# A change to a kernel

A Trainium2 kernel in raw Bass. Each change is traced through the code before it is run; then its result is given, and at the end why.

## The inputs

The reference program's inputs, by name, type and shape:

~~~text
x: float32 [2, 2048, 512]
ctx_1024: float32 [2, 128, 512]
mask_Bx1x1xS2_ik0: int32 [2, 1, 1, 128]
mask_1x1xSxS2_ik0: int32 [1, 1, 2048, 128]
g_xattn: float32 [1]
g_ffn: float32 [1]
L0_xattn_Wq: float32 [512, 512]
L0_xattn_bq: float32 [512]
L0_xattn_Wk: float32 [512, 512]
L0_xattn_bk: float32 [512]
L0_xattn_Wv: float32 [512, 512]
L0_xattn_bv: float32 [512]
L0_ffn_router: float32 [512, 8]
L0_ffn_experts_gate: float32 [8, 512, 256]
L0_ffn_experts_up: float32 [8, 512, 256]
L0_ffn_experts_down: float32 [8, 256, 512]
L0_ffn_shared_gate: float32 [512, 512]
L0_ffn_shared_up: float32 [512, 512]
L0_ffn_shared_down: float32 [512, 512]
~~~

## The kernel

This version passes the check below. Parts that the changes do not touch are left out, as marked.

~~~python
from contextlib import ExitStack
import concourse.bass as bass
import numpy as np
from concourse import mybir
F32, F16 = mybir.dt.float32, mybir.dt.float16
I32, U32 = mybir.dt.int32, mybir.dt.uint32
ALU = mybir.AluOpType
ACT = mybir.ActivationFunctionType
AX = mybir.AxisListType
P = 128
B, S, E = 2, 2048, 512
T = 128
H, D = 16, 32
NX, DX, DS, TOP = 8, 256, 512, 2
TOK = B * S
NT = TOK // P
EC = E // P
HG = H // EC
REGION = TOK
SLOTS = TOK * TOP // P + NX - 1
LISTS = (NX + 1) * REGION
EPS = 1e-5
MASKED = -1e30
LOWEST = -3e38
X_SCALE = 1024.0
W_TOP = 16384.0
H_TOP = 16384.0
TINY = 2.0 ** -100
SMALL = 2.0 ** -40
LO_UP = 2048.0
EXPONENT = 0x7F800000
def build(nc, x, ctx_t, pad, sub, gates, wq_t, wk_t, wv_t, bq, bk, bv, router, w_gu, w_down, s_gu, s_down, out):
# ... lines 33 to 35 left out
    HALF = NT // B
    x1_dram = nc.dram_tensor("x1_rows", [TOK, E], F32).ap()
    xn_dram = nc.dram_tensor("normed_rows", [TOK, E], F32).ap()
    xt_dram = nc.dram_tensor("normed_transposed", [NT, P, 2 * E], F16).ap()
    list_dram = nc.dram_tensor("token_of_row", [LISTS, 1], I32).ap()
    y_dram = nc.dram_tensor("expert_rows", [SLOTS * P, E], F32).ap()
    with ExitStack() as ctx:
        def sb(name, shape, dt=F32):
            return ctx.enter_context(nc.sbuf_tensor(name, shape, dt))
        def sems(names):
            return [ctx.enter_context(nc.semaphore(n)) for n in names.split()]
        bank = [ctx.enter_context(nc.psum_tensor(f"bank{i}", [P, 512], F32)) for i in range(8)]
        CH = 2048
        EXPERT_CHUNKS, SHARED_CHUNKS = NX * EC * 2 * DX // CH, EC * 2 * DS // CH
        CHUNKS = EXPERT_CHUNKS + SHARED_CHUNKS
        XD = DX // P * E
        DOWN_CHUNKS = NX * XD // CH
        ALL_CHUNKS = CHUNKS + DOWN_CHUNKS
        weights = sb("weights", [P, ALL_CHUNKS * CH])
        gu = weights[:, :].bitcast(F16)
        DOWN_AT = CHUNKS * 2 * CH
        def raw(i):
            return weights[:, bass.ds((i + 1) * CH, CH)]
        def halves(i):
            return [gu[:, bass.ds((2 * i + k) * CH, CH)] for k in range(2)]
        def by_expert(w):
            return w.rearrange("p (x n) -> p x n", n=XD)
        def down_halves(i):
            by_half = gu[:, 2 * i * CH:2 * (i + 1) * CH].rearrange("p (x a n) -> p x a n", a=2, n=XD)
            return by_half[:, :, 0], by_half[:, :, 1]
# ... lines 66 to 68 left out
        before = sb("before", [P, P], F16)
# ... lines 70 to 76 left out
        bk_s = sb("bk_s", [P, EC])
# ... lines 78 to 94 left out
        zeros_i = sb("zeros_i", [P, LISTS // P], I32)
        seen = sb("seen", [P, NX], F16)
        prob_all = sb("prob_all", [P, NT * TOP])
        row_list = sb("row_list", [P, NT * TOP])
        row_all = sb("row_all", [P, NT * TOP], U32)
        slot_row = sb("slot_row", [P, SLOTS], I32)
        slot_expert = sb("slot_expert", [P, SLOTS], I32)
        ARENA = 21 * 1024
        arena = sb("arena", [P, ARENA])
        top = [0]
        def carve(cols):
            top[0] += cols
            assert top[0] <= ARENA, top[0]
            return arena[:, top[0] - cols:top[0]]
        wq = carve(EC * E).bitcast(F16).rearrange("p (a n) -> p a n", a=2)
        kbd = carve(B * EC * HG * T).rearrange("p (b c n) -> p b c n", b=B, c=EC)
        vaug = carve(B * H * (D + 1)).rearrange("p (b h d) -> p b h d", b=B, h=H)
        score = [carve(H * T) for _ in range(2)]
        wk_s = score[0].rearrange("p (c n) -> p c n", c=EC)
        wv_s = score[1].rearrange("p (c n) -> p c n", c=EC)
        probs_t = [carve(HG * T) for _ in range(2)]
        x_in = [carve(E) for _ in range(2)]
        xn = [carve(E) for _ in range(2)]
        last_raw = arena[:, top[0] - 4 * E:top[0]]
        x_res = [carve(E) for _ in range(2)]
        x_hi, x_lo = carve(E // 2).bitcast(F16), carve(E // 2).bitcast(F16)
        q_t = [carve(E) for _ in range(2)]
        attn = carve(E)
        x1 = [carve(E) for _ in range(2)]
        xn2 = [carve(E) for _ in range(2)]
        x2t = [carve(E).bitcast(F16) for _ in range(2)]
# ... lines 126 to 150 left out
        SD = DS // P * E
        swd = carve(3 * SD // 2).bitcast(F16).rearrange("p (a n) -> p a n", a=3)
        id_in = [carve(1).bitcast(I32) for _ in range(4)]
        xg = [carve(E) for _ in range(4)]
        g_hi = [carve(E // 2).bitcast(F16) for _ in range(2)]
        g_lo = [carve(E // 2).bitcast(F16) for _ in range(2)]
        g_act = [carve(DX) for _ in range(2)]
        g_h = [carve(DX) for _ in range(2)]
        g_h_hi = [carve(DX // 2).bitcast(F16) for _ in range(2)]
        g_h_lo = [carve(DX // 2).bitcast(F16) for _ in range(2)]
        g_top = carve(1)
        g_size = [carve(1) for _ in range(4)]
        g_scale = [carve(1) for _ in range(2)]
        g_ht = carve(DX).bitcast(F16)
        g_y = [carve(E) for _ in range(2)]
        PASS2_END = top[0]
        SCORES_END = EC * E + B * EC * HG * T + B * H * (D + 1) + 2 * H * T
        PLAN = NX * NT + 3 * NX + NX * NX + 2 * SLOTS * NX + 2 * SLOTS + NT * TOP * NX
        top[0] = SCORES_END - PLAN
        assert top[0] >= PASS2_END
        reached = carve(NX * NT)
        n_tiles, upto, ahead = carve(NX), carve(NX), carve(NX)
        below = carve(NX * NX)
        passed = carve(SLOTS * NX)
        passed_n = carve(SLOTS * NX)
        expert_f, row_sf = carve(SLOTS), carve(SLOTS)
        later = carve(NT * TOP * (NX - 1))
        row_slots = carve(NT * TOP)
        swd_raw = carve(SD)
        top[0] = PASS2_END
        f_x = [carve(E).bitcast(F16) for _ in range(2)]
        f_x1 = [carve(E) for _ in range(2)]
# ... lines 183 to 199 left out
        const_set, pool_set, peak_set, peak_moved, diag_ready, scale_set, prep_hi, prep_lo, kv_mm, kv_set, gate_set, router_hi, router_lo = sems(
            "const_set pool_set peak_set peak_moved diag_ready scale_set prep_hi prep_lo kv_mm kv_set gate_set router_hi router_lo")
# ... lines 202 to 204 left out
        s_done, max_done, shift_done, exp_done, pt_done, pt_ready, av_done, neg_done = sems(
            "s_done max_done shift_done exp_done pt_done pt_ready av_done neg_done")
# ... lines 207 to 219 left out
        def tile(J, v, lag, deep=2, span=2):
            return span * J + (v - lag), span // deep * J + (v - lag) // deep, (v - lag) % deep
        def live(n, total):
            return not isinstance(n, int) or 0 <= n < total
        def need(eng, sem, value):
            if not isinstance(value, int) or value > 0:
                eng.wait_ge(sem, value)
        def hold(eng, passed_by, *waits):
            for sem, value in waits:
                need(eng, sem, value)
            if not all(isinstance(value, int) for _, value in waits):
                eng.sem_inc(passed_by, 1)
        def pipeline(eng, body, total, lag, span=2, beside=None, inside=None, head=0, start=0):
            head = max(head, lag + 2 + span - 1) // span
            def written_out(its):
                for it in its:
                    body(it // span, it % span)
                    if beside is not None:
                        beside(it)
            written_out(range(start, head * span))
            with eng.Fori(head, total // span) as J:
                for v in range(span):
                    body(J, v)
                    if inside is not None:
                        inside(J, v)
            written_out(range(total // span * span, total + lag))
        def group(n, k, of=EC):
            return n * of + k + 1
        RANK_AT = 64
        K_BANK = 2
        LAG1, LAG2, LAG3, SPAN2 = 8, 4, 4, 4
        SPLIT_STEP = 1
# ... lines 252 to 254 left out
        def found_at(it):
            k = it - PEAK_AT
            return peak_order[sum(peak_counts[:max(k, 0)]):sum(peak_counts[:max(k + 1, 0)])]
        SPLIT_J = HEAD1 // 2
        SPREAD_IT = HEAD1 - 1
        def split_beside(it):
            k = it - NT
            return range(CHUNKS + k * SPLIT_STEP, CHUNKS + min((k + 1) * SPLIT_STEP, DOWN_CHUNKS - 1)) if k >= 0 else []
        def down_raw(i):
            return raw(i) if i < ALL_CHUNKS - 1 else last_raw
# ... lines 265 to 267 left out
        def chunk_src(i):
            if i >= CHUNKS:
                return w_down_flat[:, (i - CHUNKS) * CH:(i - CHUNKS + 1) * CH]
            n = EXPERT_CHUNKS
            return w_gu_flat[:, i * CH:(i + 1) * CH] if i < n else s_gu_flat[:, (i - n) * CH:(i - n + 1) * CH]
# ... lines 273 to 275 left out
        def _(sp):
            sp.dma_start(wq_raw, wq_t.rearrange("p c n -> p (c n)")).then_inc(wq_in, 16)
            for dst, src in ((gate_raw[:, :], gates), (bq_s[:, :], bq), (bk_s[:, :], bk), (bv_s, bv),
                             (router_s[:, :, :], router), (pad_raw[:, :, :], pad)):
                sp.dma_start(dst, src).then_inc(small_in, 16)
            sp.dma_start(ctx_s, ctx_t).then_inc(kv_in, 16)
            sp.dma_start(wk_s, wk_t).then_inc(kv_in, 16)
            def body(J, v):
                n, j, u = tile(J, v, 6)
# ... lines 285 to 304 left out
            def beside(it):
                if it == 1:
                    sp.dma_start(wv_s, wv_t).then_inc(v_in, 16)
                if it == NT + 1:
                    sp.wait_ge(xt_done, NT)
                    sp.dma_start(last_raw, chunk_src(ALL_CHUNKS - 1)).then_inc(chunk_in[-1], 16)
            pipeline(sp, body, NT, LAG1, beside=beside, head=HEAD1)
            for u in range(2):
# ... lines 313 to 319 left out
            def body2(J, v):
                s, j, u = tile(J, v, 0, 4, SPAN2)
                if live(s, SLOTS):
                    need(sp, xg_here[u], 16 * j)
                    r = sp.value_load(slot_row[0:1, bass.ds(s, 1)], min_val=0, max_val=LISTS - P)
                    sp.dma_start(id_in[u], list_dram[bass.ds(r, P), :]).then_inc(id_here[u], 16)
            def body3(J, v):
                n, j, u = tile(J, v, 0)
                if live(n, NT):
                    need(sp, fu_done, n - 1)
                    sp.dma_start(f_x[u], xt_dram[bass.ds(n, 1)].rearrange("a p d -> (a p) d")).then_inc(f_x_here[u], 16)
                n, j, u = tile(J, v, 2)
                if live(n, NT):
                    need(sp, f_out_ready, n - 1)
                    sp.dma_start(f_x1[u], x1_dram[bass.ds(j * P + u * S, P), :]).then_inc(f_x1_here[u], 16)
            def beside2(it):
                if it == 3:
                    sp.wait_ge(prep_lo, 1 + ALL_CHUNKS)
                    sp.dma_start(swd_raw, s_down.rearrange("p c n -> p (c n)")).then_inc(swd_in, 16)
                if it >= SLOTS:
                    body3((it - SLOTS) // 2, (it - SLOTS) % 2)
# ... lines 341 to 343 left out
        def _(pool):
# ... lines 345 to 356 left out
            g.affine_select(out=before[:, :], in_=ones[:, :], compare_op=ALU.is_gt, fill=0.0, base=0,
                            pattern=[[1, P]], channel_multiplier=-1).then_inc(const_set, 1)
            g.iota(expert_no[:, :], [[1, NX]], base=0, channel_multiplier=0, allow_small_or_imprecise_dtypes=True).then_inc(const_set, 1)
            g.iota(region_at[:, :], [[REGION, NX]], base=0, channel_multiplier=0, allow_small_or_imprecise_dtypes=True).then_inc(const_set, 1)
            g.iota(token_no[:, :, :], [[P, HALF], [S, B]], base=0, channel_multiplier=1).then_inc(const_set, 1)
            g.iota(step_at[:, :], [[P, NT]], base=0, channel_multiplier=0, allow_small_or_imprecise_dtypes=True).then_inc(const_set, 1)
            g.iota(slot_no[:, :], [[1, SLOTS]], base=0, channel_multiplier=0, allow_small_or_imprecise_dtypes=True).then_inc(const_set, 1)
            g.iota(upto_e[:, :, :], [[1, NX], [-1, NX]], base=0, channel_multiplier=0, allow_small_or_imprecise_dtypes=True).then_inc(const_set, 1)
            pool.wait_ge(small_in, 96)
            pool.wait_ge(const_set, 8)
# ... lines 367 to 372 left out
            def body(J, v):
                def shift(k):
                    n, j, u = tile(J, v, 3)
                    if live(n, NT):
                        pool.wait_ge(max_done, group(n, k))
                        sc = score[u].rearrange("p (h t) -> p h t", h=H)[:, k * HG:(k + 1) * HG, :]
                        mx = peaks_of[u][:, k * HG:(k + 1) * HG].unsqueeze(2).to_broadcast([P, HG, T])
                        g.tensor_tensor(sc, sc, mx, ALU.subtract).then_inc(shift_done, 1)
# ... lines 381 to 390 left out
                if live(n, NT):
                    pool.wait_ge(mask_half, n + 1)
                    g.tensor_tensor(mask_bias[u], mask_bias[u], pad_bias[:, u, :], ALU.add).then_inc(mask_set, 1)
                shift(2)
                n, j, u = tile(J, v, 5)
                if live(n, NT):
                    hold(pool, pool_passed, (ln2_mv, n + 1))
                    g.tensor_scalar(norm2[u][:, 0:1], mv2[u][:, 1:2], EPS, None, ALU.add).then_inc(ln2_eps, 1)
                    pool.wait_ge(ln2_eps, n + 1)
                    g.tensor_tensor(norm2[u][:, 1:2], norm2[u][:, 0:1], half_power[:, :], ALU.pow).then_inc(ln2_std, 1)
                n, j, u = tile(J, v, 0)
                if live(n, NT):
                    hold(pool, pool_passed, (ln1_mv, n + 1))
                    g.tensor_scalar(norm[u][:, 0:1], mv[u][:, 1:2], EPS, None, ALU.add).then_inc(ln1_eps, 1)
                    pool.wait_ge(ln1_eps, n + 1)
                    g.tensor_tensor(norm[u][:, 1:2], norm[u][:, 0:1], half_power[:, :], ALU.pow).then_inc(ln1_std, 1)
# ... lines 407 to 419 left out
            def body2(J, v):
                s, j, u = tile(J, v, 0, 4, SPAN2)
                if live(s, SLOTS):
                    hold(pool, pool_passed, (gt_done, s - 3), (id_here[u], 16 * (j + 1)))
                    g.indirect_dma_start(xg[u], None, xn_dram, bass.IndirectOffsetOnAxis(ap=id_in[u], axis=0)).then_inc(xg_here[u], 16)
            def body3(J, v):
                n, j, u = tile(J, v, 1)
                if live(n, NT):
                    need(pool, f_y_here[u], 16 * TOP * j)
                    for k in range(TOP):
                        g.tensor_copy(f_idx[u][k], row_all[:, bass.ds(n * TOP + k, 1)]).then_inc(f_idx_ready, 1)
                    hold(pool, pool_passed, (f_idx_ready, n * TOP + TOP), (f_c2_done, n - 1))
                    for k in range(TOP):
                        g.indirect_dma_start(f_y[u][k], None, y_dram, bass.IndirectOffsetOnAxis(ap=f_idx[u][k], axis=0)).then_inc(f_y_here[u], 16)
            def beside2(it):
                if it == SLOTS + 1:
                    for u in range(2):
                        pool.wait_ge(y_out[u], 16 * ((SLOTS + 1 - u) // 2))
                if it >= SLOTS:
                    body3((it - SLOTS) // 2, (it - SLOTS) % 2)
# ... lines 440 to 442 left out
        def _(act):
# ... lines 444 to 448 left out
            act.wait_ge(scale_set, 1)
            a.activation(wq[:, 0, :], wq_raw, ACT.Copy, scale=w_scale[:, 0:1]).then_inc(prep_hi, 1)
            act.wait_ge(scale_set, 2)
            a.activation(router_w[:, 0], router_s[:, :, :], ACT.Copy, scale=w_scale[:, 4:5]).then_inc(router_hi, 1)
            def body(J, v):
# ... lines 454 to 458 left out
                def take_probs(k):
                    n, j, u = tile(J, v, 4)
                    if live(n, NT):
                        act.wait_ge(pt_done, group(n, k))
                        need(act, av_done, group(n, k - 2))
                        a.activation(probs_t[k % 2], bank[4 + k % 2][:, :], ACT.Copy).then_inc(pt_ready, 1)
                def exponent(k):
                    n, j, u = tile(J, v, 3)
                    if live(n, NT):
                        act.wait_ge(shift_done, group(n, k, EC - 1))
                        sc = score[u][:, k * HG * T:(k + 1) * HG * T]
                        a.activation(sc, sc, ACT.Exp).then_inc(exp_done, 1)
# ... lines 471 to 494 left out
                if live(n, NT):
                    act.wait_ge(neg_done, n + 1)
                    for h in range(H - HG, H):
                        sc = score[u][:, h * T:(h + 1) * T]
                        last = a.activation(sc, sc, ACT.Exp, bias=peaks_neg[:, h - H + HG:h - H + HG + 1])
                    last.then_inc(exp_done, 1)
                n, j, u = tile(J, v, 2)
                if live(n, NT):
                    act.wait_ge(q_done, n + 1)
                    need(act, s_done, group(n - 2, EC - 1))
                    for c in range(EC):
                        last = a.activation(q_t[u][:, c * P:(c + 1) * P], bank[0][:, c * P:(c + 1) * P], ACT.Identity,
                                            scale=w_back[:, 0:1], bias=bq_s[:, c:c + 1])
                    last.then_inc(q_ready, 1)
            def beside(it):
                for i in found_at(it + 2):
# ... lines 511 to 523 left out
            def down_high(i):
                act.wait_ge(prep_lo, i + 1)
                act.wait_ge(chunk_in[i], 32)
                a.activation(down_halves(i)[0], by_expert(down_raw(i)), ACT.Copy, scale=w_scale[:, 2:3]).then_inc(prep_hi, 1)
            def inside(J, v):
                if v != 0:
                    return
                i = J - SPLIT_J
                act.wait_ge(prep_lo, i + 1)
                a.activation(halves(i)[0], raw(i), ACT.Copy, scale=w_scale[:, 1:2]).then_inc(prep_hi, 1)
            pipeline(act, body, NT, LAG1, beside=beside, inside=inside, head=HEAD1)
            down_high(ALL_CHUNKS - 1)
# ... lines 536 to 562 left out
            def body3(J, v):
                n, j, u = tile(J, v, 2)
                if live(n, NT):
                    act.wait_ge(f_h_ready, n + 1)
                    need(act, fd_done, n - 1)
                    a.activation(f_h_hi[u], f_h[u], ACT.Copy, scale=1.0 / LO_UP).then_inc(f_h_hi_done, 1)
                n, j, u = tile(J, v, 4)
                if live(n, NT):
                    act.wait_ge(f_out_ready, n + 1)
                    act.dma_start(out_tiles[bass.ds(j + u * HALF, 1)].rearrange("a p d -> (a p) d"), f_out[u]).then_inc(f_out_done[u], 16)
                n, j, u = tile(J, v, 1)
                if live(n, NT):
                    act.wait_ge(fu_done, n + 1)
                    need(act, f_h_ready, n - 1)
                    a.activation(f_act[u], bank[2 + u][:, :], ACT.Silu, scale=w_back[:, 1:2]).then_inc(f_act_ready, 1)
            def beside2(it):
                if it == 4:
                    act.wait_ge(scale_set, 5)
                    a.activation(swd[:, 0, :], swd_raw, ACT.Copy, scale=w_scale[:, 3:4]).then_inc(prep_hi, 1)
                if it == 6:
                    act.wait_ge(prep_hi, 2 + ALL_CHUNKS)
                    a.activation(swd[:, 2, :], swd[:, 0, :], ACT.Copy, scale=1.0 / LO_UP).then_inc(prep_hi, 1)
                if it >= SLOTS:
                    body3((it - SLOTS) // 2, (it - SLOTS) % 2)
            pipeline(act, body2, SLOTS, LAG2, SPAN2, beside=beside2)
            pipeline(act, body3, NT, LAG3, start=LAG2)
            for u in range(2):
                act.wait_ge(f_out_done[u], 16 * HALF)
        @block.vector
        def _(dve):
            d = nc.vector
            d.memset(kbd, 0.0).then_inc(kv_set, 1)
            dve.wait_ge(pool_set, 6)
            d.memset(vaug[:, :, :, D:D + 1], 1.0)
            dve.wait_ge(wq_in, 16)
            d.tensor_reduce(peak[:, 0:1], wq_raw, AX.X, ALU.max, apply_absolute_value=True)
            dve.wait_ge(small_in, 96)
            d.tensor_reduce(peak[:, 19:20], router_s[:, :, :].rearrange("p c n -> p (c n)"), AX.X, ALU.max, apply_absolute_value=True).then_inc(peak_set, 1)
            scales, scaled = [0], [0]
            SPREAD_AT = 256
            def spread_peaks(b, k):
                dve.wait_ge(peak_moved, 2 * k - 1)
                d.tensor_reduce(peak_top[:, :], bank[b][:, 0:P], AX.X, ALU.max).then_inc(scale_step, 1)
                scales[0] += 1
                dve.wait_ge(scale_step, scales[0])
                d.tensor_scalar(peak_diag[:, :], ident[:, :], peak_top[:, :], None, ALU.mult).then_inc(diag_ready, 1)
                dve.wait_ge(peak_moved, 2 * k)
# ... lines 610 to 620 left out
                back = 1.0 / W_TOP if i in (2, 3) else 1.0 / (W_TOP * X_SCALE)
                d.tensor_scalar(w_back[:, i:i + 1], w_back[:, i:i + 1], back, None, ALU.mult)
                d.tensor_scalar(w_scale[:, i:i + 1], w_scale[:, i:i + 1], W_TOP, None, ALU.mult).then_inc(scale_set, 1)
                scaled[0] += 1
                dve.wait_ge(scale_set, scaled[0])
            spread_peaks(6, 1)
            scale_of(0, 6, 0)
            scale_of(4, 6, 19)
            def query_weights():
                dve.wait_ge(router_hi, 1)
                d.scalar_tensor_tensor(router_w[:, 1], router_s[:, :, :], w_scale[:, 4:5], router_w[:, 0], ALU.mult, ALU.subtract).then_inc(router_lo, 1)
                dve.wait_ge(prep_hi, 1)
                d.scalar_tensor_tensor(wq[:, 1, :], wq_raw, w_scale[:, 0:1], wq[:, 0, :], ALU.mult, ALU.subtract).then_inc(prep_lo, 1)
            def keys_and_values():
                dve.wait_ge(small_in, 96)
                dve.wait_ge(kv_set, 1)
                for c in range(EC):
                    dve.wait_ge(kv_mm, 1)
                    for h in range(HG):
                        rows = slice(h * D, (h + 1) * D)
                        last = d.tensor_scalar(kbd[rows, :, c, h * T:(h + 1) * T], bank[K_BANK + c][rows, 0:B * T].rearrange("p (b t) -> p b t", b=B),
                                               bk_s[rows, c:c + 1], float(D) ** -0.5, ALU.add, ALU.mult)
                last.then_inc(kv_set, 1)
                dve.wait_ge(kv_mm, 2)
                for b in range(B):
                    last = d.tensor_tensor(vaug[:, b, :, 0:D], bank[6 + b][:, :].rearrange("p (h d) -> p h d", h=H),
                                           bv_s.rearrange("p (h d) -> p h d", h=H), ALU.add)
                last.then_inc(kv_set, 1)
            dve.wait_ge(gate_set, 2)
            dve.wait_ge(const_set, 11)
            dve.wait_ge(seen_zero, 1)
            def body(J, v):
                def maxima(k):
                    n, j, u = tile(J, v, 3)
                    if live(n, NT):
                        hold(dve, dve_passed, (s_done, group(n, k)), (mask_set, n + 1), (pt_done, group(n - 2, k)))
                        for h in range(HG):
                            hh = k * HG + h
                            last = d.tensor_tensor_reduce(score[u][:, hh * T:(hh + 1) * T], bank[2 + k % 2][:, h * T:(h + 1) * T],
                                                          mask_bias[u], 1.0, LOWEST, ALU.add, ALU.max, peaks_of[u][:, hh:hh + 1])
                        last.then_inc(max_done, 1)
                hs = H // 2
                def normalise(half, lag):
                    n, j, u = tile(J, v, lag)
                    if live(n, NT):
                        av = bank[6 + half][:, 0:hs * (D + 1)].rearrange("p (h d) -> p h d", h=hs)
                        inv = inv_sum[:, half * hs:(half + 1) * hs]
                        dve.wait_ge(av_done, group(n, 2 * half + 1))
                        d.reciprocal(inv, av[:, :, D]).then_inc(inv_done[half], 1)
                        dve.wait_ge(inv_done[half], n + 1)
                        d.tensor_tensor(attn[:, half * hs * D:(half + 1) * hs * D].rearrange("p (h d) -> p h d", h=hs), av[:, :, 0:D],
                                        inv.unsqueeze(2).to_broadcast([P, hs, D]), ALU.mult).then_inc(attn_done[half], 1)
                n0, j0, u0 = tile(J, v, 0)
                n5, j5, u5 = tile(J, v, 5)
                n7, j7, u7 = tile(J, v, 7)
                n8, j8, u8 = tile(J, v, 8)
                n, j, u = tile(J, v, 6)
                if live(n, NT):
                    dve.wait_ge(ln2_std, n + 1)
                    need(dve, x2t_done, n - 1)
                    need(dve, xn2_out[u], 16 * j)
                    d.tensor_scalar(xn2[u], x1[u], mv2[u][:, 0:1], norm2[u][:, 1:2], ALU.subtract, ALU.mult).then_inc(xn2_ready, 1)
                n, j, u = tile(J, v, 2)
                if live(n, NT):
                    dve.wait_ge(hi_ready, n + 1)
                    d.scalar_tensor_tensor(x_lo, bank[0][:, :], X_SCALE, x_hi, ALU.mult, ALU.subtract).then_inc(lo_ready, 1)
                maxima(0)
                if live(n8, NT):
                    dve.wait_ge(rank_done, n8 + 1)
                    if live(n7, NT):
                        dve.wait_ge(logits_done, n7 + 1)
                    d.tensor_tensor(at_row, bank[1][:, RANK_AT:RANK_AT + NX], region_at[:, :], ALU.add).then_inc(at_row_done, 1)
                    d.tensor_tensor(seen[:, :], seen[:, :], chosen[u8], ALU.add).then_inc(seen_done, 1)
                if live(n7, NT):
                    dve.wait_ge(logits_done, n7 + 1)
                    d.tensor_reduce(logit_top, bank[1][:, 0:NX], AX.X, ALU.max, negate=True).then_inc(logit_max, 1)
                    dve.wait_ge(logit_max, n7 + 1)
                    d.tensor_scalar(logit_neg, logit_top, w_back[:, 4:5], None, ALU.mult).then_inc(logit_shift, 1)
                maxima(1)
                normalise(1, 5)
                if live(n5, NT):
                    dve.wait_ge(res_here[u5], 16 * (j5 + 1))
                    dve.wait_ge(attn_done[0], n5 + 1)
                    dve.wait_ge(attn_done[1], n5 + 1)
                    need(dve, x1_out[u5], 16 * j5)
                    d.scalar_tensor_tensor(x1[u5], attn, gate[:, 0:1], x_res[u5], ALU.mult, ALU.add).then_inc(x1_ready, 1)
                maxima(2)
                if live(n5, NT):
                    dve.wait_ge(x1_ready, n5 + 1)
                    d.bn_stats(stats2[u5], x1[u5]).then_inc(ln2_stats, 1)
                maxima(EC - 1)
                if live(n7, NT):
                    hold(dve, dve_passed, (r_exp_done, n7 + 1))
                    d.max(r_top, r_exp).then_inc(r_top_done, 1)
                    d.reciprocal(r_inv, r_sum).then_inc(r_inv_done, 1)
                n, j, u = tile(J, v, 3)
                if live(n, NT):
                    dve.wait_ge(max_done, group(n, EC - 1))
                    need(dve, exp_done, group(n - 1, EC - 1))
                    d.tensor_scalar(peaks_neg, peaks_of[u][:, H - HG:H], -1.0, None, ALU.mult).then_inc(neg_done, 1)
                if live(n5, NT):
                    hold(dve, dve_passed, (ln2_stats, n5 + 1))
# ... lines 723 to 726 left out
                if live(n8, NT):
                    dve.wait_ge(at_row_done, n8 + 1)
                    d.tensor_tensor_reduce(junk[0], at_row, first[u8], 1.0, 0.0, ALU.mult, ALU.add, row_f[:, 0:1])
                    d.tensor_tensor_reduce(junk[1], at_row, second[u8], 1.0, 0.0, ALU.mult, ALU.add, row_f[:, 1:2]).then_inc(row_f_done, 1)
                if live(n7, NT):
                    dve.wait_ge(r_idx_done, n7 + 1)
# ... lines 733 to 736 left out
                    dve.wait_ge(first_done, n7 + 1)
                    d.tensor_tensor(chosen[u7], first[u7], second[u7], ALU.add).then_inc(chosen_done, 1)
                n, j, u = tile(J, v, 6)
                if live(n, NT):
# ... lines 741 to 754 left out
            def beside(it):
                def largest(i, w):
                    dve.wait_ge(chunk_in[i], 16)
                    d.tensor_reduce(peak[:, 1 + i:2 + i], w, AX.X, ALU.max, apply_absolute_value=True).then_inc(peak_step, 1)
                if it == 0:
                    query_weights()
# ... lines 761 to 764 left out
                if it == PEAK_AT + len(peak_counts) - 1:
                    dve.wait_ge(peak_step, ALL_CHUNKS)
                    d.tensor_reduce(peak[:, 16:17], peak[:, 1:1 + CHUNKS], AX.X, ALU.max)
                    d.tensor_reduce(peak[:, 17:18], peak[:, 1 + CHUNKS:1 + ALL_CHUNKS], AX.X, ALU.max).then_inc(peak_set, 1)
                if it == SPREAD_IT:
                    spread_peaks(0, 2)
# ... lines 771 to 774 left out
            def down_low(i):
                hi, lo = down_halves(i)
                dve.wait_ge(prep_hi, i + 2)
                d.scalar_tensor_tensor(lo, by_expert(down_raw(i)), w_scale[:, 2:3], hi, ALU.mult, ALU.subtract).then_inc(prep_lo, 1)
            def inside(J, v):
                if v != 1:
                    return
                i = J - SPLIT_J
                hi, lo = halves(i)
                dve.wait_ge(prep_hi, i + 2)
                d.scalar_tensor_tensor(lo, raw(i), w_scale[:, 1:2], hi, ALU.mult, ALU.subtract).then_inc(prep_lo, 1)
            pipeline(dve, body, NT, LAG1, beside=beside, inside=inside, head=HEAD1)
            d.drain().then_inc(pass1_over, 1)
            steps = [0]
            def link(ins):
                steps[0] += 1
                ins.then_inc(plan_step, 1)
                dve.wait_ge(plan_step, steps[0])
# ... lines 793 to 821 left out
            def body2(J, v):
# ... lines 823 to 840 left out
                if live(s, SLOTS):
# ... lines 842 to 844 left out
                    dve.wait_ge(g_h_ready, s + 1)
                    d.tensor_reduce(g_top, g_h[u], AX.X, ALU.max, apply_absolute_value=True).then_inc(g_top_done, 1)
                    dve.wait_ge(g_top_done, s + 1)
                    d.tensor_scalar(size, g_top, TINY, 1.0 / H_TOP, ALU.max, ALU.mult).then_inc(g_size_done, 1)
                    dve.wait_ge(g_size_done, s + 1)
                    d.reciprocal(g_scale[u], size).then_inc(g_scale_done, 1)
            def body3(J, v):
                n, j, u = tile(J, v, 2)
                if live(n, NT):
                    dve.wait_ge(f_h_hi_done, n + 1)
                    d.scalar_tensor_tensor(f_h_lo[u], f_h_hi[u], -LO_UP, f_h[u], ALU.mult, ALU.add).then_inc(f_h_lo_done, 1)
                n, j, u = tile(J, v, 3)
                if live(n, NT):
                    dve.wait_ge(f_y_here[u], 16 * TOP * (j + 1))
                    d.tensor_scalar(f_c0, f_y[u][0], prob_all[:, bass.ds(n * TOP, 1)], None, ALU.mult).then_inc(f_c0_done, 1)
                    dve.wait_ge(fd_done, n + 1)
                    dve.wait_ge(f_c0_done, n + 1)
                    d.scalar_tensor_tensor(f_c1, bank[6 + u][:, :], f_back[:, :], f_c0, ALU.mult, ALU.add).then_inc(f_c1_done, 1)
                    dve.wait_ge(f_c1_done, n + 1)
                    d.scalar_tensor_tensor(f_c2, f_y[u][1], prob_all[:, bass.ds(n * TOP + 1, 1)], f_c1, ALU.mult, ALU.add).then_inc(f_c2_done, 1)
                    dve.wait_ge(f_c2_done, n + 1)
                    dve.wait_ge(f_x1_here[u], 16 * (j + 1))
                    need(dve, f_out_done[u], 16 * j)
                    d.scalar_tensor_tensor(f_out[u], f_c2, gate[:, 1:2], f_x1[u], ALU.mult, ALU.add).then_inc(f_out_ready, 1)
                n, j, u = tile(J, v, 1)
                if live(n, NT):
                    dve.wait_ge(f_act_ready, n + 1)
                    need(dve, f_h_lo_done, n - 1)
                    d.scalar_tensor_tensor(f_h[u], bank[4 + u][:, :], h_scale[:, :], f_act[u], ALU.mult, ALU.mult).then_inc(f_h_ready, 1)
            def beside2(it):
                if it == 1:
                    dve.wait_ge(swd_in, 16)
                    d.tensor_reduce(peak[:, 18:19], swd_raw, AX.X, ALU.max, apply_absolute_value=True).then_inc(peak_set, 1)
                if it == 2:
                    spread_peaks(4, 3)
# ... lines 880 to 883 left out
                if it == 5:
                    dve.wait_ge(prep_hi, 2 + ALL_CHUNKS)
                    d.scalar_tensor_tensor(swd[:, 1, :], swd_raw, w_scale[:, 3:4], swd[:, 0, :], ALU.mult, ALU.subtract).then_inc(prep_lo, 1)
                if it >= SLOTS:
                    body3((it - SLOTS) // 2, (it - SLOTS) % 2)
# ... lines 889 to 891 left out
        def _(pe):
            t = nc.tensor
            def transposes(dst, src, count):
                for c in range(count):
                    last = t.transpose(dst[:, c * P:(c + 1) * P], src[:, c * P:(c + 1) * P],
                                       (ident16 if src.dtype == F16 else ident)[:, :])
                return last
            def split_product(dst, hi, lo, w_hi, w_lo, chunks=EC):
                for c in range(chunks):
                    rows = slice(c * P, (c + 1) * P)
                    t.matmul(dst, hi[:, rows], w_hi(c), start=(c == 0), stop=False)
                    t.matmul(dst, hi[:, rows], w_lo(c), start=False, stop=False)
                    last = t.matmul(dst, lo[:, rows], w_hi(c), start=False, stop=(c == chunks - 1))
                return last
            def turn_peaks(b, k):
                pe.wait_ge(peak_set, k)
                t.transpose(bank[b][:, 0:P], peak[:, :], ident[:, :]).then_inc(peak_moved, 1)
                pe.wait_ge(diag_ready, k)
                t.matmul(bank[b][:, 256:256 + P], ones_f[:, :], peak_diag[:, :], start=True, stop=True).then_inc(peak_moved, 1)
            pe.wait_ge(const_set, 1)
            pe.wait_ge(pool_set, 6)
            turn_peaks(6, 1)
            pe.wait_ge(kv_in, 32)
            for co in range(EC):
                for ci in range(EC):
                    last = t.matmul(bank[K_BANK + co][:, 0:B * T], wk_s[:, ci, co * P:(co + 1) * P], ctx_s[:, ci, :],
                                    start=(ci == 0), stop=(ci == EC - 1))
            last.then_inc(kv_mm, 1)
            def values():
                pe.wait_ge(v_in, 16)
                for b in range(B):
                    for ci in range(EC):
                        last = t.matmul(bank[6 + b][:, :], ctx_s[:, ci, b * T:(b + 1) * T], wv_s[:, ci, :],
                                        start=(ci == 0), stop=(ci == EC - 1))
                last.then_inc(kv_mm, 1)
            def body(J, v):
                n, j, u = tile(J, v, 2)
                if live(n, NT):
                    pe.wait_ge(xn_ready, n + 1)
                    need(pe, q_ready, n)
                    transposes(bank[0], xn[u], EC).then_inc(xt_done, 1)
                def scores(k):
                    n, j, u = tile(J, v, 3)
                    if live(n, NT):
                        pe.wait_ge(q_ready, n + 1)
                        need(pe, max_done, group(n, k - 2))
                        if it_is_first(n, k):
                            pe.wait_ge(kv_set, 2)
                        t.matmul(bank[2 + k % 2][:, :], q_t[u][:, k * P:(k + 1) * P], kbd[:, u, k, :],
                                 start=True, stop=True).then_inc(s_done, 1)
                def turn_probs(k):
                    n, j, u = tile(J, v, 4)
                    if live(n, NT):
                        pe.wait_ge(exp_done, group(n, k))
                        need(pe, pt_ready, group(n, k - 2))
                        transposes(bank[4 + k % 2], score[u][:, k * HG * T:(k + 1) * HG * T], HG).then_inc(pt_done, 1)
                def mix_values(k):
                    n, j, u = tile(J, v, 4)
                    if live(n, NT):
                        pe.wait_ge(pt_ready, group(n, k))
                        half = k // 2
                        if it_is_first(n, k):
                            pe.wait_ge(kv_set, 3)
                        need(pe, attn_done[half], n)
                        for h in range(HG):
                            at = (k % 2 * HG + h) * (D + 1)
                            last = t.matmul(bank[6 + half][:, at:at + D + 1], probs_t[k % 2][:, h * P:(h + 1) * P],
                                            vaug[:, u, k * HG + h, :], start=True, stop=True)
                        last.then_inc(av_done, 1)
                def queries(chunks):
                    n, j, u = tile(J, v, 2)
                    if live(n, NT):
                        pe.wait_ge(lo_ready, n + 1)
                        if it_is_first(n, chunks[0]):
                            pe.wait_ge(prep_lo, 1)
                        for co in chunks:
                            dst = bank[0][:, co * P:(co + 1) * P]
                            for ci in range(EC):
                                at = ci * E + co * P
                                xs = slice(ci * P, (ci + 1) * P)
                                t.matmul(dst, wq[:, 0, at:at + P], x_hi[:, xs], start=(ci == 0), stop=False)
                                t.matmul(dst, wq[:, 0, at:at + P], x_lo[:, xs], start=False, stop=False)
                                last = t.matmul(dst, wq[:, 1, at:at + P], x_hi[:, xs], start=False, stop=(ci == EC - 1))
                        if chunks[-1] == EC - 1:
                            last.then_inc(q_done, 1)
                turn_probs(0)
                turn_probs(1)
                scores(0)
                scores(1)
                mix_values(0)
                scores(2)
                mix_values(1)
                scores(3)
                turn_probs(2)
                turn_probs(3)
                n, j, u = tile(J, v, 6)
                if live(n, NT):
                    pe.wait_ge(xn2_ready, n + 1)
                    need(pe, r_exp_done, n)
                    need(pe, at_row_done, n - 1)
                    transposes(bank[1], xn2[u], EC).then_inc(x2t_done, 1)
                queries((0, 1))
                queries((2, 3))
                mix_values(2)
                mix_values(3)
                n6, j6, u6 = tile(J, v, 6)
                if live(n6, NT):
                    pe.wait_ge(x2t_ready, n6 + 1)
                n, j, u = tile(J, v, 7)
                if live(n, NT):
# ... lines 1002 to 1004 left out
                    t.matmul(ranks, before[:, :], chosen[u], start=True, stop=False)
                    t.matmul(ranks, ones[:, :], seen[:, :], start=False, stop=True).then_inc(rank_done, 1)
                if live(n6, NT):
                    if it_is_first(n6, 0):
                        pe.wait_ge(router_lo, 1)
                    last = split_product(bank[1][:, 0:NX], x2t[u6][:, 0:E], x2t[u6][:, E:2 * E],
                                         lambda c: router_w[:, 0, c, :], lambda c: router_w[:, 1, c, :])
                    last.then_inc(logits_done, 1)
            def it_is_first(n, k):
                return isinstance(n, int) and n == 0 and k == 0
            def beside(it):
                if it == 2:
                    values()
                if it == SPREAD_IT:
                    pe.wait_ge(q_ready, it - 1)
                    turn_peaks(0, 2)
                    pe.wait_ge(scale_set, 4)
            pipeline(pe, body, NT, LAG1, beside=beside, head=HEAD1)
            pe.wait_ge(seen_done, NT)
            pe.wait_ge(q_ready, NT)
            t.matmul(bank[0][:, 0:NX], ones[:, :], seen[:, :], start=True, stop=True).then_inc(counts_done, 1)
            t.drain().then_inc(pass1_over, 1)
            pe.wait_ge(pass1_over, 5)
            pe.wait_ge(prep_lo, 1 + CHUNKS)
            pe.wait_ge(plan_ready, 2)
            def body2(J, v):
# ... lines 1031 to 1052 left out
                if live(s, SLOTS):
# ... lines 1054 to 1056 left out
                    if isinstance(s, int) and s == 0:
                        pe.wait_ge(prep_lo, 1 + ALL_CHUNKS)
                    split_product(bank[6 + u][:, :], g_ht[:, 0:DX], g_ht[:, DX:2 * DX],
                                  lambda c: gu[:, bass.ds(e * (2 * XD) + (DOWN_AT + c * E), E)],
                                  lambda c: gu[:, bass.ds(e * (2 * XD) + (DOWN_AT + XD + c * E), E)], DX // P).then_inc(gd_done, 1)
            def shared(c, part, half, dc):
                at = (2 * c + part) * DS + dc * P
                return gu[:, bass.ds((2 * (EXPERT_CHUNKS + at // CH) + half) * CH + at % CH, P)]
            def body3(J, v):
                n, j, u = tile(J, v, 1)
                if live(n, NT):
                    pe.wait_ge(f_x_here[u], 16 * (j + 1))
                    need(pe, f_h_ready, n - 1)
                    for part in range(2):
                        for dc in range(DS // P):
                            dst = bank[2 + 2 * part + u][:, dc * P:(dc + 1) * P]
                            for c in range(EC):
                                x_hi_c, x_lo_c = f_x[u][:, c * P:(c + 1) * P], f_x[u][:, E + c * P:E + (c + 1) * P]
                                t.matmul(dst, shared(c, part, 0, dc), x_hi_c, start=(c == 0), stop=False)
                                t.matmul(dst, shared(c, part, 0, dc), x_lo_c, start=False, stop=False)
                                last = t.matmul(dst, shared(c, part, 1, dc), x_hi_c, start=False, stop=(c == EC - 1))
                    last.then_inc(fu_done, 1)
                n, j, u = tile(J, v, 2)
                if live(n, NT):
                    pe.wait_ge(f_h_lo_done, n + 1)
                    need(pe, f_out_ready, n - 1)
                    for c in range(DS // P):
                        hi, lo = f_h_hi[u][:, c * P:(c + 1) * P], f_h_lo[u][:, c * P:(c + 1) * P]
                        w_hi, w_lo, w_small = (swd[:, k, c * E:(c + 1) * E] for k in range(3))
                        t.matmul(bank[6 + u][:, :], hi, w_hi, start=(c == 0), stop=False)
                        t.matmul(bank[6 + u][:, :], hi, w_lo, start=False, stop=False)
                        last = t.matmul(bank[6 + u][:, :], lo, w_small, start=False, stop=(c == DS // P - 1))
                    last.then_inc(fd_done, 1)
            def beside2(it):
                if it == 2:
                    turn_peaks(4, 3)
                if it == SLOTS + 1:
                    pe.wait_ge(g_h_ready, SLOTS)
                if it == SLOTS + 2:
                    pe.wait_ge(g_ht_ready, SLOTS)
                if it == SLOTS + 3:
                    pe.wait_ge(g_y_ready, SLOTS)
                    pe.wait_ge(prep_lo, 2 + ALL_CHUNKS)
                    pe.wait_ge(prep_hi, 3 + ALL_CHUNKS)
                if it >= SLOTS:
                    body3((it - SLOTS) // 2, (it - SLOTS) % 2)
            pipeline(pe, body2, SLOTS, LAG2, SPAN2, beside=beside2)
            pipeline(pe, body3, NT, LAG3, start=LAG2)
def kernel(**inputs):
    import concourse.bacc as bacc
    from concourse.bass_utils import run_bass_kernel_spmd
    got = {k: np.asarray(v) for k, v in inputs.items()}
    def rows(w, *lead):
        w = w.reshape(*w.shape[:-2], w.shape[-2] // P, P, w.shape[-1])
        return np.ascontiguousarray(np.moveaxis(w, -2, 0))
    def cols(b):
        return np.ascontiguousarray(b.reshape(EC, P).T)
    gate_up = np.concatenate([got["L0_ffn_experts_gate"], got["L0_ffn_experts_up"]], axis=-1)
    shared_gate_up = np.concatenate([got["L0_ffn_shared_gate"], got["L0_ffn_shared_up"]], axis=-1)
    arrays = {
        "x": got["x"],
        "ctx_t": rows(got["ctx_1024"].reshape(B * T, E).T),
        "pad": np.broadcast_to(got["mask_Bx1x1xS2_ik0"].reshape(1, B, T), (P, B, T)),
        "sub": got["mask_1x1xSxS2_ik0"],
        "gates": np.broadcast_to(np.concatenate([got["g_xattn"], got["g_ffn"]]).reshape(1, 2), (P, 2)),
        "wq_t": rows(got["L0_xattn_Wq"].T),
        "wk_t": rows(got["L0_xattn_Wk"].T),
        "wv_t": rows(got["L0_xattn_Wv"].T),
        "bq": cols(got["L0_xattn_bq"]),
        "bk": cols(got["L0_xattn_bk"]),
        "bv": np.broadcast_to(got["L0_xattn_bv"].reshape(1, E), (P, E)),
        "router": rows(got["L0_ffn_router"]),
        "w_gu": rows(gate_up),
        "w_down": rows(got["L0_ffn_experts_down"]),
        "s_gu": rows(shared_gate_up),
        "s_down": rows(got["L0_ffn_shared_down"]),
    }
    arrays = {f"in_{k}": np.ascontiguousarray(v) for k, v in arrays.items()}
    nc = bacc.Bacc("TRN2", target_bir_lowering=False, num_devices=1)
    args = [nc.dram_tensor(k, v.shape, mybir.dt.from_np(v.dtype), kind="ExternalInput").ap() for k, v in arrays.items()]
    out = nc.dram_tensor("out", (B, S, E), F32, kind="ExternalOutput").ap()
    build(nc, *args, out)
    r = run_bass_kernel_spmd(nc, [arrays], core_ids=[0])
    return r.results[0]["out"]
~~~

## The check

Each version is built for the chip and then run in the instruction-level simulator with its race detector on. The run must end, and the outputs must be finite and agree with the reference within bounds. A version can fail by a data race, a semaphore race, a deadlock, NaN or inf, wrong values, a read of memory that it has not written, or a refusal by the build. The simulator fills memory that was never written with NaN and refuses most reads of bytes that still belong to an earlier tile. The race detector takes semaphore waits and drains, with what follows from them, as order. Queue order serves between TensorE's matmuls and transposes, except in the row-tile case below; on another engine it does not order a compute instruction's write after an earlier compute instruction's read, whatever the distance. It also counts as data races, when nothing orders them, two engines on one PSUM bank and 32-partition quadrant, reads included; two matmuls from different row tiles of one tiling mode into one bank and quadrant; and two Pool instructions in which different Q7 cores both read or both write the same 16 partitions, the cores being counted from each operand's start partition. A wait on an engine's compute instruction covers its earlier compute instructions. Most reads of SBUF or PSUM bytes last written under another tensor's name are refused, padding included.

## Change 1, to the kernel above

~~~diff
--- before.py
+++ after.py
@@ -107,7 +107,8 @@
             assert top[0] <= ARENA, top[0]
             return arena[:, top[0] - cols:top[0]]
         wq = carve(EC * E).bitcast(F16).rearrange("p (a n) -> p a n", a=2)
-        kbd = carve(B * EC * HG * T).rearrange("p (b c n) -> p b c n", b=B, c=EC)
+        k_t = carve(B * EC * T).rearrange("p (c b t) -> p c b t", b=B, c=EC)
+        carve((HG - 1) * B * EC * T)
         vaug = carve(B * H * (D + 1)).rearrange("p (b h d) -> p b h d", b=B, h=H)
         score = [carve(H * T) for _ in range(2)]
         wk_s = score[0].rearrange("p (c n) -> p c n", c=EC)
@@ -164,7 +165,7 @@
         g_ht = carve(DX).bitcast(F16)
         g_y = [carve(E) for _ in range(2)]
         PASS2_END = top[0]
-        SCORES_END = EC * E + B * EC * HG * T + B * H * (D + 1) + 2 * H * T
+        SCORES_END = EC * E + HG * B * EC * T + B * H * (D + 1) + 2 * H * T
         PLAN = NX * NT + 3 * NX + NX * NX + 2 * SLOTS * NX + 2 * SLOTS + NT * TOP * NX
         top[0] = SCORES_END - PLAN
         assert top[0] >= PASS2_END
@@ -591,7 +592,6 @@
         @block.vector
         def _(dve):
             d = nc.vector
-            d.memset(kbd, 0.0).then_inc(kv_set, 1)
             dve.wait_ge(pool_set, 6)
             d.memset(vaug[:, :, :, D:D + 1], 1.0)
             dve.wait_ge(wq_in, 16)
@@ -633,13 +633,10 @@
                 d.scalar_tensor_tensor(wq[:, 1, :], wq_raw, w_scale[:, 0:1], wq[:, 0, :], ALU.mult, ALU.subtract).then_inc(prep_lo, 1)
             def keys_and_values():
                 dve.wait_ge(small_in, 96)
-                dve.wait_ge(kv_set, 1)
+                dve.wait_ge(kv_mm, 1)
                 for c in range(EC):
-                    dve.wait_ge(kv_mm, 1)
-                    for h in range(HG):
-                        rows = slice(h * D, (h + 1) * D)
-                        last = d.tensor_scalar(kbd[rows, :, c, h * T:(h + 1) * T], bank[K_BANK + c][rows, 0:B * T].rearrange("p (b t) -> p b t", b=B),
-                                               bk_s[rows, c:c + 1], float(D) ** -0.5, ALU.add, ALU.mult)
+                    last = d.tensor_scalar(k_t[:, c], bank[K_BANK + c][:, 0:B * T].rearrange("p (b t) -> p b t", b=B),
+                                           bk_s[:, c:c + 1], float(D) ** -0.5, ALU.add, ALU.mult)
                 last.then_inc(kv_set, 1)
                 dve.wait_ge(kv_mm, 2)
                 for b in range(B):
@@ -685,6 +682,7 @@
                     dve.wait_ge(hi_ready, n + 1)
                     d.scalar_tensor_tensor(x_lo, bank[0][:, :], X_SCALE, x_hi, ALU.mult, ALU.subtract).then_inc(lo_ready, 1)
                 maxima(0)
+                maxima(1)
                 if live(n8, NT):
                     dve.wait_ge(rank_done, n8 + 1)
                     if live(n7, NT):
@@ -696,7 +694,6 @@
                     d.tensor_reduce(logit_top, bank[1][:, 0:NX], AX.X, ALU.max, negate=True).then_inc(logit_max, 1)
                     dve.wait_ge(logit_max, n7 + 1)
                     d.tensor_scalar(logit_neg, logit_top, w_back[:, 4:5], None, ALU.mult).then_inc(logit_shift, 1)
-                maxima(1)
                 normalise(1, 5)
                 if live(n5, NT):
                     dve.wait_ge(res_here[u5], 16 * (j5 + 1))
@@ -934,11 +931,16 @@
                     n, j, u = tile(J, v, 3)
                     if live(n, NT):
                         pe.wait_ge(q_ready, n + 1)
-                        need(pe, max_done, group(n, k - 2))
+                        need(pe, max_done, group(n, k - 1))
                         if it_is_first(n, k):
-                            pe.wait_ge(kv_set, 2)
-                        t.matmul(bank[2 + k % 2][:, :], q_t[u][:, k * P:(k + 1) * P], kbd[:, u, k, :],
-                                 start=True, stop=True).then_inc(s_done, 1)
+                            pe.wait_ge(kv_set, 1)
+                        for c in range(EC):
+                            for g in (k, k + 1):
+                                rows = slice(g * D, (g + 1) * D)
+                                mm = t.matmul(bank[2 + g % 2][:, c * T:(c + 1) * T], q_t[u][rows, c * P:(c + 1) * P],
+                                              k_t[rows, c, u, :], start=True, stop=True)
+                                if c == EC - 1:
+                                    mm.then_inc(s_done, 1)
                 def turn_probs(k):
                     n, j, u = tile(J, v, 4)
                     if live(n, NT):
@@ -951,7 +953,7 @@
                         pe.wait_ge(pt_ready, group(n, k))
                         half = k // 2
                         if it_is_first(n, k):
-                            pe.wait_ge(kv_set, 3)
+                            pe.wait_ge(kv_set, 2)
                         need(pe, attn_done[half], n)
                         for h in range(HG):
                             at = (k % 2 * HG + h) * (D + 1)
@@ -977,12 +979,10 @@
                 turn_probs(0)
                 turn_probs(1)
                 scores(0)
-                scores(1)
                 mix_values(0)
+                mix_values(1)
+                turn_probs(2)
                 scores(2)
-                mix_values(1)
-                scores(3)
-                turn_probs(2)
                 turn_probs(3)
                 n, j, u = tile(J, v, 6)
                 if live(n, NT):
@@ -1094,10 +1094,10 @@
                     pe.wait_ge(g_h_ready, SLOTS)
                 if it == SLOTS + 2:
                     pe.wait_ge(g_ht_ready, SLOTS)
+                    pe.wait_ge(prep_lo, 2 + ALL_CHUNKS)
+                    pe.wait_ge(prep_hi, 3 + ALL_CHUNKS)
                 if it == SLOTS + 3:
                     pe.wait_ge(g_y_ready, SLOTS)
-                    pe.wait_ge(prep_lo, 2 + ALL_CHUNKS)
-                    pe.wait_ge(prep_hi, 3 + ALL_CHUNKS)
                 if it >= SLOTS:
                     body3((it - SLOTS) // 2, (it - SLOTS) % 2)
             pipeline(pe, body2, SLOTS, LAG2, SPAN2, beside=beside2)
@@ -1109,6 +1109,8 @@
     def rows(w, *lead):
         w = w.reshape(*w.shape[:-2], w.shape[-2] // P, P, w.shape[-1])
         return np.ascontiguousarray(np.moveaxis(w, -2, 0))
+    def by_row_group(w):
+        return np.moveaxis(w.reshape(*w.shape[:-1], HG, H // HG, D), -3, -2).reshape(w.shape)
     def cols(b):
         return np.ascontiguousarray(b.reshape(EC, P).T)
     gate_up = np.concatenate([got["L0_ffn_experts_gate"], got["L0_ffn_experts_up"]], axis=-1)
@@ -1119,11 +1121,11 @@
         "pad": np.broadcast_to(got["mask_Bx1x1xS2_ik0"].reshape(1, B, T), (P, B, T)),
         "sub": got["mask_1x1xSxS2_ik0"],
         "gates": np.broadcast_to(np.concatenate([got["g_xattn"], got["g_ffn"]]).reshape(1, 2), (P, 2)),
-        "wq_t": rows(got["L0_xattn_Wq"].T),
-        "wk_t": rows(got["L0_xattn_Wk"].T),
+        "wq_t": rows(by_row_group(got["L0_xattn_Wq"].T)),
+        "wk_t": rows(by_row_group(got["L0_xattn_Wk"].T)),
         "wv_t": rows(got["L0_xattn_Wv"].T),
-        "bq": cols(got["L0_xattn_bq"]),
-        "bk": cols(got["L0_xattn_bk"]),
+        "bq": cols(by_row_group(got["L0_xattn_bq"])),
+        "bk": cols(by_row_group(got["L0_xattn_bk"])),
         "bv": np.broadcast_to(got["L0_xattn_bv"].reshape(1, E), (P, E)),
         "router": rows(got["L0_ffn_router"]),
         "w_gu": rows(gate_up),
~~~

### Trace

1. Hunks in order.
 - `kbd` (4096 columns) becomes `k_t`, `carve(B * EC * T)`, plus an unnamed carve.
 - `SCORES_END` is rewritten.
 - The DVE `memset(kbd)` with its `kv_set` increment goes.
 - `keys_and_values` writes `k_t` from banks 2-5.
 - DVE `maxima(1)` moves up beside `maxima(0)`.
 - `scores(k)` serves groups k and k+1 with 32-row operands into banks 2 and 3. Its `max_done` and `kv_set` values change.
 - `mix_values` waits for `kv_set` 2.
 - PE's call order changes.
 - Two tail waits move to `SLOTS + 2`.
 - The host permutes the columns of Wq, Wk, bq and bk.

2. Space. B*EC*T = 2*4*128 = 1024 and (HG-1)*1024 = 3072, together 4096. The old carve was 2*4*4*128 = 4096. `vaug` and all later offsets stay put, and `SCORES_END` has the same value. The 3072 spare columns get no zeros now; no printed pass-1 name addresses them, and later carves have their own names and writers.

3. Does the head order still match? The output index is h*32+d with h = 4a+b. `reshape(..., HG, H // HG, D)` followed by `moveaxis(-3, -2)` puts it at b*128 + a*32 + d. So chunk c = b, row group g = a, and h = 4g+c. `scores` writes group g, chunk c to `bank[2 + g % 2][:, c * T:(c + 1) * T]`. `maxima(k)` reads `bank[2 + k % 2][:, h * T:...]` as head `k * HG + h`. With k = g and h = c they are equal. Example: head 9 is g=2, c=1, bank 2, columns 128-255. V is not permuted, and `mix_values` indexes `vaug[:, u, k * HG + h, :]` in the original order. bq and bk take the same permutation as their weights.

4. Who writes `k_t`? Four `tensor_scalar` instructions cover all 128 partitions, each c, both b and all t. Source columns `0:B*T` are ordered b then t, as is `k_t[:, c]`. Bias `bk_s[:, c:c+1]` is per partition and the scale D^-0.5 is kept. The read `k_t[rows, c, u, :]` takes batch u, as `kbd[:, u, k, :]` did. The old zero blocks contributed nothing to the product, so 32-row contraction gives the same score.

5. `kv_set` counts. With the memset gone, keys give 1 and values give 2. PE waits 1 before n=0 scores and 2 before the first `mix_values`. The ones in `vaug` are written by an earlier DVE `memset`, which the wait for 2 covers. The keys' reads of banks 2-5 finish before count 1, so the n=0 scores into banks 2 and 3 are behind them. Banks 4 and 5 get probabilities only after `exp_done`, which itself follows scores. The one `kv_mm` wait ahead of the loop replaces four identical ones, and the dropped `kv_set` wait ordered only the memset.

6. Operand legality. `q_t[u][rows, c*P:...]` is 32 partitions by 128 and starts at 0, 32, 64 or 96; `k_t[rows, c, u, :]` starts at the same partition. The Trainium skill, on TensorE, allows those four row positions, matching the operands' start partitions. Output is 128 fp32 columns inside one bank. Each matmul has `start=True, stop=True`; clearing bits across the bank leaves earlier columns' data, and nothing accumulates.

7. Can two row tiles meet in one bank? The Trainium skill's PSUM page says different row tiles must not write one bank and quadrant together.
 - In `scores(0)`, g=0 writes only bank 2 and g=1 only bank 3.
 - In `scores(2)`, g=2 takes bank 2 and g=3 bank 3. So tile 0 must finish before tile 2 in bank 2.
 - `need(pe, max_done, group(n, k - 1))` for k=2 gives 4n+2. Both `maxima(0)` and `maxima(1)` are done, each having waited `s_done` 4n+1 or 4n+2.
 - For k=0 the value is 4n: all four maxima of tile n-1. With n=0 it is 0 and skipped; no row tile came earlier.
 - Middle trip n=10: waits 40 then 42. Last n=31: 124 then 126.
 Row tiles are ordered through DVE.

8. `s_done` counts. At c=3 the g=k matmul increments, then g=k+1: 4n+1, 4n+2, then 4n+3, 4n+4. Does DVE read bank 2 while PE still works? After 4n+1 only g=1, c=3 remains, into bank 3. `maxima(1)` waits for that one. Then PE may not touch banks 2 or 3 until 4n+2 maxima. ACT's rewrite of `q_t[u]` waits `s_done` for group 3 of n-2, which is the last matmul of that tile. No pair overlaps.

9. Does moved `maxima(1)` lose a wait? It holds its own `s_done`, `mask_set` and `pt_done` for n-2, so the score and peak buffers are free. The lag-8 and lag-7 work now follows it; those need `rank_done` and `logits_done` from earlier PE iterations. No reader needed them before group 1.

10. Can PE and DVE cycle? PE stands at `scores(2)` waiting 4n+2. DVE reaches `maxima(1)` after `hi_ready`, whose `xt_done` comes from PE's first transpose of the trip. `maxima(0)` and `maxima(1)` need only `scores(0)`, already issued, and `pt_done` of n-2. That closes. At n=0 (trip 3), this needs 2 maxima, likewise reachable. PE's bank 1 transposes wait `at_row_done` and `r_exp_done`, later on PE than `scores(2)`; DVE's at-row and logit lines stand after `maxima(1)` and need no later PE work of that trip.

11. Can PE and ACT cycle? Before `scores(2)` now stand `mix_values(1)` and `turn_probs(2)`. `mix_values(1)` needs `take_probs(1)`, which needs `turn_probs(1)`, already issued, and `av_done` 4m from the last trip. `turn_probs(2)` needs `pt_ready` of group 0 and `exp_done` 4m+3, from ACT's preceding trip. A cycle would need ACT to place `exponent(2)` ahead of `take_probs(1)`. The calls are in left-out lines 471 to 494, so this cannot be decided from print. `take_probs(2)` or `take_probs(3)` ahead of `exponent(2)` does no harm: `turn_probs(2)` precedes `scores(2)`, and `turn_probs(3)` follows it with only `pt_ready` of group 1 due. Of this trip's scores, `exponent(0)` and `exponent(1)` need only `scores(0)`, earlier on PE than both `mix_values`.

12. `mix_values(1)` against bank 6: its `attn_done[0]` value n is what `mix_values(0)` already waited for, so moving it adds no new condition. Bank 7 is still read by `normalise(1, 5)` while PE writes bank 6. `turn_probs(2)` into bank 4 keeps its `pt_ready` wait.

13. Tail waits. SLOTS = 64+7 = 71, so they move from trip 74 to 73. `body3(1, 0)` there runs lag 2, n=0, the first `swd` use, so the waits now precede it. The increments come at trips 4-6 of ACT and DVE, so no new cycle arises. `g_y_ready` stays at 74.

14. Weighing. The riskiest new access is row tile 2 writing bank 2 after row tile 0; `need(pe, max_done, group(n, k - 1))` closes it. The head permutation, counts and storage close. What remains open is ACT's unseen call order and the builder's treatment of 32-row operands at partition 96. No printed line fails; the forecast is a pass.

Verdict before the run: it passes the check (chance of passing: 82 in 100).

### Result

The version passed the check. It also gave the right result on a Trainium2 chip.

## Why change 1 passed

A near version failed with a data race:

~~~text
PsumBankConflict: PSUM bank conflict (core 0): PE WRITE(bank2) and the earlier PE WRITE(bank2) both use PSUM bank 2, partitions 0-31, and nothing orders them: the earlier instruction is PE instruction #83 and engine PE is only synchronized with PE instructions through #70. PSUM collision: two Tensor Engine matmuls from different row tiles (stationary operands at SBUF partitions 0 and 32, tiling mode 32x128) write the same PSUM bank quadrant (partitions 0-127 and 0-127) without ordering. The PE array runs different row tiles of one tiling mode concurrently; on trn2 this is NRT error 1004 (PSUM_COLLISION) at 4 or more fp32 columns per matmul and silently wrong sums at 1-2 columns.
[cut]
~~~

From that version to this one:

~~~diff
--- before.py
+++ after.py
@@ -683,4 +683,5 @@
                     d.scalar_tensor_tensor(x_lo, bank[0][:, :], X_SCALE, x_hi, ALU.mult, ALU.subtract).then_inc(lo_ready, 1)
                 maxima(0)
+                maxima(1)
                 if live(n8, NT):
                     dve.wait_ge(rank_done, n8 + 1)
@@ -694,5 +695,4 @@
                     dve.wait_ge(logit_max, n7 + 1)
                     d.tensor_scalar(logit_neg, logit_top, w_back[:, 4:5], None, ALU.mult).then_inc(logit_shift, 1)
-                maxima(1)
                 normalise(1, 5)
                 if live(n5, NT):
@@ -932,12 +932,14 @@
                     if live(n, NT):
                         pe.wait_ge(q_ready, n + 1)
-                        need(pe, max_done, group(n, k - 2))
+                        need(pe, max_done, group(n, k - 1))
                         if it_is_first(n, k):
                             pe.wait_ge(kv_set, 1)
-                        for h in range(HG):
-                            rows = slice(h * D, (h + 1) * D)
-                            last = t.matmul(bank[2 + k % 2][:, h * T:(h + 1) * T], q_t[u][rows, k * P:(k + 1) * P], k_t[rows, k, u, :],
-                                            start=True, stop=True)
-                        last.then_inc(s_done, 1)
+                        for c in range(EC):
+                            for g in (k, k + 1):
+                                rows = slice(g * D, (g + 1) * D)
+                                mm = t.matmul(bank[2 + g % 2][:, c * T:(c + 1) * T], q_t[u][rows, c * P:(c + 1) * P],
+                                              k_t[rows, c, u, :], start=True, stop=True)
+                                if c == EC - 1:
+                                    mm.then_inc(s_done, 1)
                 def turn_probs(k):
                     n, j, u = tile(J, v, 4)
@@ -978,10 +980,8 @@
                 turn_probs(1)
                 scores(0)
-                scores(1)
                 mix_values(0)
+                mix_values(1)
+                turn_probs(2)
                 scores(2)
-                mix_values(1)
-                scores(3)
-                turn_probs(2)
                 turn_probs(3)
                 n, j, u = tile(J, v, 6)
@@ -1110,4 +1110,6 @@
         w = w.reshape(*w.shape[:-2], w.shape[-2] // P, P, w.shape[-1])
         return np.ascontiguousarray(np.moveaxis(w, -2, 0))
+    def by_row_group(w):
+        return np.moveaxis(w.reshape(*w.shape[:-1], HG, H // HG, D), -3, -2).reshape(w.shape)
     def cols(b):
         return np.ascontiguousarray(b.reshape(EC, P).T)
@@ -1120,9 +1122,9 @@
         "sub": got["mask_1x1xSxS2_ik0"],
         "gates": np.broadcast_to(np.concatenate([got["g_xattn"], got["g_ffn"]]).reshape(1, 2), (P, 2)),
-        "wq_t": rows(got["L0_xattn_Wq"].T),
-        "wk_t": rows(got["L0_xattn_Wk"].T),
+        "wq_t": rows(by_row_group(got["L0_xattn_Wq"].T)),
+        "wk_t": rows(by_row_group(got["L0_xattn_Wk"].T)),
         "wv_t": rows(got["L0_xattn_Wv"].T),
-        "bq": cols(got["L0_xattn_bq"]),
-        "bk": cols(got["L0_xattn_bk"]),
+        "bq": cols(by_row_group(got["L0_xattn_bq"])),
+        "bk": cols(by_row_group(got["L0_xattn_bk"])),
         "bv": np.broadcast_to(got["L0_xattn_bv"].reshape(1, E), (P, E)),
         "router": rows(got["L0_ffn_router"]),
~~~

The riskiest place is two row tiles meeting in one PSUM bank and quadrant. The deciding rule is on the skill's PSUM page, and the near version's message states it too: TensorE writes from different row tiles of one tiling mode into one bank and quadrant need ordering by software.

The near version looped `for h in range(HG)` with `rows = slice(h * D, (h + 1) * D)` into the single `bank[2 + k % 2]`, so row tiles 0, 32, 64 and 96 wrote one bank back to back with no wait between. The message names the first pair: stationary operands at partitions 0 and 32, bank 2.

Here `bank[2 + g % 2]` ties the bank to the row group: group 0 writes only bank 2 and group 1 only bank 3, then groups 2 and 3 take the same banks. Between the two calls, `need(pe, max_done, group(n, k - 1))` gives 4n+2 for k=2. DVE reaches that only after `maxima(0)` and `maxima(1)`, which hold `s_done` 4n+1 and 4n+2, so row tiles 0 and 1 have completed. For k=0 the value 4n covers tile n-1. `by_row_group` makes head 4g+c land at group g, chunk c, so the four heads that one `scores` call writes into a bank share a row tile.

The pass shows no deadlock in the new order.

The trace in hindsight. The forecast was right. Step 7 decided it: row groups 0 and 2 share bank 2, 1 and 3 share bank 3, and the `max_done` waits 4n and 4n+2 order them; its values 40 and 42, 124 and 126 recount correctly. Step 3's head mapping and step 8's `s_done` counts hold.

Step 12 is false in "value n is what `mix_values(0)` already waited for, so moving it adds no new condition": the move also puts `mix_values(1)`'s `pt_ready` wait, 4m+2, ahead of `scores(2)`; step 11 does treat that wait.

Step 10 is false in "need only": the `hold` in `maxima` also waits for `mask_set` n+1, as step 9 says. `maxima(0)` waited for the same value before the change, so no new cycle comes of it.

Step 11 rested on ACT's left-out lines 471 to 494; the pass settles that doubt, and likewise the 32-row operands at partition 96.

To carry over. When a contraction is split into 32-row tiles, list for each PSUM bank and quadrant the row tiles of one tiling mode that write it, and find a completed wait or an explicit drain between any two different ones, because TensorE queue order does not serve there.
